# A change to a kernel

A Trainium2 kernel in raw Bass. Each change is traced through the code before it is run; then its result is given, and at the end why.

## The kernel

This version passes the check below. Parts that the changes do not touch are left out, as marked.

~~~python
from contextlib import ExitStack
import numpy as np
import concourse.bass as bass
from concourse import mybir
ALU = mybir.AluOpType
ACT = mybir.ActivationFunctionType
# ... lines 7 to 12 stand in the diff
NSTATE = 16
NTAP = 4
QC = P - NSTATE
HEADS, HDIM = 16, 16
HROW = 32
EXPERTS = 8
SP_MAX = 40.0
class Sem:
    def __init__(self, nc, ctx, name):
        self.handle = ctx.enter_context(nc.semaphore(name))
        self.count = 0
class Queue:
    def __init__(self, nc, ctx, name, engine):
        self.engine, self.waited = engine, {}
        self.sem = Sem(nc, ctx, "done_" + name)
    def wait(self, *marks):
        for m in marks:
            if m is None or self.waited.get(m[0], 0) >= m[1]:
                continue
            self.waited[m[0]] = m[1]
            self.engine.wait_ge(m[0].handle, m[1])
    def do(self, f):
        f(self.engine)
    def mark(self, f):
        self.sem.count += 1
        f(self.engine).then_inc(self.sem.handle, 1)
        return (self.sem, self.sem.count)
    def load(self, sem, f):
        sem.count += 16
        f(self.engine).then_inc(sem.handle, 16)
        return (sem, sem.count)
    def last(self):
        return (self.sem, self.sem.count) if self.sem.count else None
def build(nc, d, out, upto=3):
    B, S, D = d["x"].shape
    T = B * S
    NT, TB_, KD = T // P, S // P, D // P
# ... lines 50 to 53 left out
    NCH = -(-S // QC)
# ... lines 55 to 57 left out
    F = d["W1"].shape[1]
    FT = F // P
    with ExitStack() as ctx:
        pe, dve, act, pool, sp = (
# ... lines 62 to 64 left out
        def sb(c, name, shape, dt=F32):
            return c.enter_context(nc.sbuf_tensor(name, shape, dt))
        def sem(name):
            return Sem(nc, ctx, name)
        def load(name, dst, src, *after):
            sp.wait(*after)
            return sp.load(sem("ld_" + name), lambda e: e.dma_start(dst, src))
# ... lines 72 to 75 left out
        psum = ctx.enter_context(nc.psum_tensor("psum", [P, 8, 512], F32))
        ident = sb(ctx, "ident", [P, P])
        xm = sb(ctx, "xm", [P, NT, D])
# ... lines 79 to 82 left out
        ld_ident = load("ident", ident[:], d["ident"])
        ld_x = [load(f"x{b}", xm[:, b * TB_:(b + 1) * TB_, :], x_tok[:, b * TB_:(b + 1) * TB_, :]) for b in range(B)]
        m_eps = dve.mark(lambda e: e.memset(epst[:], EPS))
        def layernorm(b, src, src_marks, dst_free=None):
            tiles = range(b * TB_, (b + 1) * TB_)
            dve.wait(*src_marks)
            for t in tiles:
                dve.mark(lambda e, t=t: e.bn_stats(stat[:, t, 0:6], src[:, t, :]))
            dve.wait(dve.last())
            for t in tiles:
                m = dve.mark(lambda e, t=t: e.bn_aggr(stat[:, t, 6:8], stat[:, t, 0:6]))
            lo, hi = b * TB_, (b + 1) * TB_
            act.wait(m, m_eps)
            m = act.mark(lambda e: e.activation(stat[:, lo:hi, 8], stat[:, lo:hi, 7], ACT.Sqrt, bias=epst[:, 0:1]))
            dve.wait(m)
            m = dve.mark(lambda e: e.reciprocal(stat[:, lo:hi, 9], stat[:, lo:hi, 8]))
            dve.wait(m, dst_free)
            for t in tiles:
                m = dve.mark(lambda e, t=t: e.tensor_scalar(xm[:, t, :], src[:, t, :], stat[:, t, 6:7], stat[:, t, 9:10],
                                                            ALU.subtract, ALU.mult))
            return m
        with ExitStack() as mc:
# ... lines 105 to 117 left out
            xnT = sb(mc, "xnT", [P, KD, S])
# ... lines 119 to 132 left out
            NDA, NH = 3, 9
# ... lines 134 to 169 left out
            pe.wait(ld_ident)
            def front(k):
                l, b = items[k]
                par = k % 2
                me, old = done[k], done[k - 2] if k >= 2 else {}
                prev = done[k - 1] if k else {}
                t0 = b * TB_
                act.wait(stream[b], prev.get("xs_read"), m_eps)
# ... lines 178 to 181 left out
                m = act.mark(lambda e: e.activation(stat[:, t0:t0 + TB_, 8], stat[:, t0:t0 + TB_, 10], ACT.Sqrt,
                                                    scale=1.0 / D, bias=epst[:, 0:1]))
# ... lines 184 to 194 left out
                for kt in range(KD):
# ... lines 196 to 198 left out
                    dve.wait(m, prev.get("xnT_read"), wt["normw"])
# ... lines 200 to 202 left out
                def project(m8):
                    i, bk = xbank()
                    pe.wait(m_xn, wt["w_in", l])
# ... lines 206 to 210 left out
                for m4 in range(ET):
                    i, bk, m = project(m4)
                    yield
                    act.wait(m, *m_zero, prev.get("xraw_read"), prev.get("uw_read"), old.get("sz_read"), wt["w_cv"])
# ... lines 215 to 227 left out
                act.wait(m, old.get("xbs_read"), wt["vecs"], x_free[i])
# ... lines 229 to 244 left out
                act.wait(m, prev.get("dbc_read"))
# ... lines 246 to 254 left out
                dve.wait(m, wt["keep"], wt["carry_id"], old.get("bcol_read"), old.get("ccol_read"))
# ... lines 256 to 261 left out
                dve.wait(m, wt["toep"], prev.get("bend_read"))
                m_bend = dve.mark(lambda e: e.tensor_scalar(bend[:], bcol[:, par], toep[:, QC - 1:QC], None, ALU.mult))
                for m4 in range(ET):
# ... lines 265 to 268 left out
                    act.wait(m, old.get("delta_read"), me["conv"])
# ... lines 270 to 275 left out
                for part in range(2):
                    act.wait(m)
                    xr2 = xraw[:, 2 * part:2 * part + 2, NTAP - 1:]
                    m2 = act.mark(lambda e: e.activation(xr2, xr2, ACT.Exp))
                    act.wait(m2)
                    m2 = act.mark(lambda e: e.activation(xr2, xr2, ACT.Ln, bias=1.0))
# ... lines 282 to 284 left out
                for m4 in range(ET):
                    dve.wait(m2)
                    m = dve.mark(lambda e: e.tensor_tensor(delta[:, par, m4, :], delta[:, par, m4, :], xraw[:, m4, NTAP - 1:], ALU.max))
                    pool.wait(m, me["xbs"], *m_zero)
# ... lines 289 to 292 left out
                for c in range(NCH):
# ... lines 294 to 297 left out
                    act.wait(m, old.get("uT_read"))
# ... lines 299 to 312 left out
            def build_filter(k, g):
# ... lines 314 to 316 left out
                par = k % 2
# ... lines 318 to 322 left out
            dA_free, h_free = [None] * NDA, [None] * NH
            y_free = [None, None]
            ready_filter = {}
            def add_state(k, n, hs, t):
                par, me = k % 2, done[k]
# ... lines 328 to 331 left out
                if n == 0:
                    dve.wait(m, y_free[par], me["ccol"])
                    f = lambda e: e.tensor_scalar(yacc[:, par, t, :], bk, c, None, ALU.mult)
                else:
                    dve.wait(m, me["y", t])
# ... lines 337 to 344 left out
            def main(k, pend, side):
                l, b = items[k]
                par = k % 2
                me = done[k]
                for n in range(NSTATE):
# ... lines 350 to 356 left out
                    for et in range(ET):
                        i, bk = bank("v", 0, v_free)
                        pe.wait(m_f, me["uT"])
                        for c in range(NCH):
                            f = lambda e: e.matmul(bk[:, c * QC:c * QC + CH[c]], uT[:, par, c, et * P:(et + 1) * P],
                                                   filt[:, slot, c, n % GN, 0:CH[c]], start=True, stop=True)
                            m_v = pe.mark(f) if c == NCH - 1 else pe.do(f)
                        a = cnt["a"] % NDA
                        cnt["a"] += 1
                        act.wait(dA_free[a], me["delta"], m_aneg)
                        m_a = act.mark(lambda e: e.activation(dA[:, a, :], delta[:, par, et, :], ACT.Exp,
                                                              scale=aneg[:, l, et, n:n + 1]))
                        s = cnt["h"] % NH
                        cnt["h"] += 1
                        dve.wait(m_v, m_a, h_free[s])
                        m_h = dve.mark(lambda e: e.tensor_tensor_scan(hst[:, s, :], dA[:, a, :], bk, 0.0, ALU.mult, ALU.add))
# ... lines 373 to 386 left out
            def back(k):
                l, b = items[k]
                par = k % 2
                me = done[k]
                for et in range(ET):
                    i, bk = xbank()
                    pe.wait(*[me["y", t] for t in range(TB_)])
                    m = transpose4(bk, [yacc[:, par, t, et * P:(et + 1) * P] for t in range(TB_)])
                    yield
                    dve.wait(m, me["xbs"])
# ... lines 397 to 399 left out
                    pool.wait(m, me["sz"])
                    m_g = pool.mark(lambda e: e.tensor_tensor(sz[:, par, et, :], sz[:, par, et, :], xd, ALU.mult))
                y_free[par] = pe.last()
                me["xbs_read"] = m_g
                yield
                yield
                for t in range(TB_):
                    i, bk = xbank()
                    pe.wait(m_g, wt["w_out"])
                    for kt in range(ET):
                        f = lambda e: e.matmul(bk[:, 0:D], sz[:, par, kt, t * P:(t + 1) * P], w_out[:, l, kt, :],
                                               start=kt == 0, stop=kt == ET - 1)
                        m = pe.mark(f) if kt == ET - 1 else pe.do(f)
                    yield
                    dve.wait(m)
                    x_free[i] = dve.mark(lambda e: e.tensor_tensor(xm[:, b * TB_ + t, :], xm[:, b * TB_ + t, :], bk[:, 0:D], ALU.add))
                me["sz_read"] = pe.last()
                stream[b] = dve.last()
            def sides(k):
                for _ in range(ET):
                    yield
                if k:
                    yield from back(k - 1)
                if k + 1 < n_items:
                    yield from front(k + 1)
            for _ in front(0):
                pass
            ready_filter[0, 0] = build_filter(0, 0)
            pend = None
            for k in range(n_items):
                pend = main(k, pend, sides(k))
            for t in range(TB_):
                add_state(*pend, t)
            for _ in back(n_items - 1):
                pass
        phase_border()
        xres = sb(ctx, "xres", [P, NT, D])
        m_x1 = []
        for b in range(B):
            r = xres[:, b * TB_:(b + 1) * TB_, :]
            dve.wait(load(f"xres{b}", r, x_tok[:, b * TB_:(b + 1) * TB_, :]))
            m_x1.append(dve.mark(lambda e: e.tensor_tensor(r, r, xm[:, b * TB_:(b + 1) * TB_, :], ALU.add)))
# ... lines 442 to 447 stand in the diff
                w_o = sb(ac, "w_o", [P, HG, D])
                b_qk = sb(ac, "b_qk", [P, 2, HG])
                b_v = sb(ac, "b_v", [P, HEADS * HROW])
                b_o = sb(ac, "b_o", [P, D])
# ... lines 452 to 726 stand in the diff
    f = np.float32
    toep = np.zeros((P, QC), np.float64)
    toep[:NSTATE] = BETA ** (np.arange(QC) + 1)
    for s in range(QC):
        toep[NSTATE + s, s:] = BETA ** np.arange(QC - s)
    keep = (np.arange(P) >= NSTATE).astype(f)[:, None]
    n_chunks = -(-512 // QC)
    carry_id = np.zeros((P, n_chunks, NSTATE), f)
    carry_id[:NSTATE] = np.eye(NSTATE, dtype=f)[:, None, :]
    spread = np.zeros((P, P), f)
    for h in range(4):
        spread[HROW * h + HDIM, HROW * h:HROW * (h + 1)] = 1
    return {"toep": toep.astype(f), "keep": keep, "carry_id": carry_id, "spread": spread,
            "ident": np.eye(P, dtype=f), "iota": np.tile(np.arange(EXPERTS, dtype=f), (P, 1))}
def layouts(i):
    c = np.ascontiguousarray
# ... lines 743 to 748 left out
    def strips(w):
        k = w.shape[0]
        o = np.zeros((k, HEADS, HROW), f)
        o[:, :, :HDIM] = w.reshape(k, HEADS, HDIM)
        return o.reshape(k, HEADS * HROW)
    d = dict(shape_constants())
# ... lines 755 to 766 left out
    ctx = i["ctx_1024"].transpose(0, 2, 1)
# ... lines 768 to 770 left out
    d["w_v"] = tiles(strips(i["L0_xattn_Wv"].T))
# ... lines 772 to 777 left out
    d["w_o"] = tiles(strips(i["L0_xattn_Wo"]).T)
    d["w_g"] = tiles(i["L0_ffn_Wg"])
    d["up"] = c(np.moveaxis(tiles(np.concatenate([i["L0_ffn_Wu"], i["L0_ffn_W1"][None]])), 1, 0))
    d["down"] = c(np.moveaxis(tiles(np.concatenate([i["L0_ffn_Wd"], i["L0_ffn_W2"][None]])), 1, 0))
# ... lines 782 to 795 left out
~~~

## The check

Each version is built for the chip and then run in the instruction-level simulator with its race detector on. The run must end, and the outputs must be finite and agree with the reference within bounds. A version can fail by a data race, a semaphore race, a deadlock, NaN or inf, wrong values, a read of memory that it has not written, or a refusal by the build. The simulator fills memory that was never written with NaN and refuses most reads of bytes that still belong to an earlier tile.

## Change 1, to the kernel above

~~~diff
--- before.py
+++ after.py
@@ -7,6 +7,7 @@
 AX = mybir.AxisListType
 F32 = mybir.dt.float32
 U32 = mybir.dt.uint32
+F32R = mybir.dt.float32r
 P = 128
 BETA = 0.6
 EPS = 1e-5
@@ -442,6 +443,8 @@
         if upto >= 2:
             with ExitStack() as ac:
                 HG = HEADS // 4
+                UH = HEADS // 2
+                UG = UH // 4
                 w_q = sb(ac, "w_q", [P, KD, HG, P])
                 w_k = sb(ac, "w_k", [P, KD, HG, P])
                 w_v = sb(ac, "w_v", [P, KD, HEADS * HROW])
@@ -452,275 +455,380 @@
                 spread = sb(ac, "spread", [P, P])
                 ctxT = sb(ac, "ctxT", [P, 2, KD, S])
                 xnT = sb(ac, "axnT", [P, KD, S])
-                qT = sb(ac, "qT", [P, HG, S])
-                kT = sb(ac, "kT", [P, HG, S])
-                vt = sb(ac, "vt", [P, TB_, HEADS * HROW])
-                nm = sb(ac, "nm", [P, 2, TB_, P])
-                pT = sb(ac, "pT", [P, 3, 2, S])
+                flat = sb(ac, "flat", [P, 2, S])
+                part = sb(ac, "part", [P, 2, 2, UG, S], F32R)
+                qk = sb(ac, "qk", [P, 2, 2, UH, S], F32R)
+                vt = sb(ac, "vt", [P, 2, TB_, HEADS * HROW])
+                nmax = sb(ac, "nmax", [P, 2, TB_, UH])
+                nsplit = sb(ac, "nsplit", [P, 2, TB_, 2 * UH], F32R)
+                nrow = sb(ac, "nrow", [2 * UH, 2, S], F32R)
+                NPT = 2
+                pT = sb(ac, "pT", [P, NPT, 4, S])
                 oT = sb(ac, "oT", [P, HG, S])
-                rc = sb(ac, "rc", [P, 2, S])
+                rc = sb(ac, "rc", [P, S])
                 aw = {n: load(n, t[:], d[n]) for n, t in (("w_q", w_q), ("w_k", w_k), ("w_v", w_v), ("w_o", w_o),
                       ("b_qk", b_qk), ("spread", spread))}
                 aw["b_v"] = load("b_v", b_v[:], d["b_v"].partition_broadcast(P))
                 aw["b_o"] = load("b_o", b_o[:], d["b_o"].partition_broadcast(P))
                 ld_ctx = [load(f"ctx{b}", ctxT[:, b], d["ctxT"][b]) for b in range(2)]
-                m_nm = pool.mark(lambda e: e.memset(nm[:], 0.0))
+                s_strip = [sem("strips0"), sem("strips1")]
+                s_rows = [sem("rows0"), sem("rows1")]
                 pair_free, pv_free, one_free = [None] * 3, [None], [None]
-                pc = {"n": 0, "p": 0}
-                pT_free = [None] * 3
-                rc_free = [None, None]
-                kv_read = q_read = None
-                oT_read = None
-                ctx_read = [None, None]
-                nm_read = [None, None]
-                spb = [None, None]
-                for b in range(B):
-                    ln = layernorm(b, xres, [m_x1[b]], None)
-                    ms = []
-                    pe.wait(ld_ident, q_read)
-                    for kt in range(KD):
-                        pe.wait(ln, pv_free[0] if kt == 0 else one_free[0])
+                pc = {"n": 0, "p": 0, "f": 0}
+                pT_free, flat_free = [None] * NPT, [None, None]
+                ctx_read, vt_read, oT_read, xnT_read, rc_read = [None, None], [None, None], [None], [None], [None]
+                ud = [dict() for _ in range(2 * B)]
+                m_v, m_x2, m_div = [None] * B, [None] * B, {}
+                def one(f_list):
+                    pe.wait(one_free[0])
+                    for f in f_list[:-1]:
+                        pe.do(f)
+                    return pe.mark(f_list[-1])
+                def prepare(u):
+                    b, half = divmod(u, 2)
+                    cp, par, me = b % 2, u % 2, ud[u]
+                    prev, old = (ud[u - 1] if u else {}), (ud[u - 2] if u > 1 else {})
+                    if half == 0:
+                        ln = layernorm(b, xres, [m_x1[b]])
+                        yield
+                        yield
+                        for kt in range(KD):
+                            pe.wait(ln)
+                            m = one([lambda e, t=t: e.transpose(psum[:, 7, t * P:(t + 1) * P], xm[:, b * TB_ + t, kt * P:(kt + 1) * P], ident[:])
+                                     for t in range(TB_)])
+                            yield
+                            dve.wait(m, xnT_read[0])
+                            one_free[0] = me["xn"] = dve.mark(lambda e: e.tensor_copy(xnT[:, kt, :], psum[:, 7, :]))
+                    else:
+                        me["xn"] = prev["xn"]
+                    for g in range(UG):
+                        for which, w, src, ready in ((1, w_k, ctxT[:, cp], ld_ctx[b]), (0, w_q, xnT, me["xn"])):
+                            hg = half * UG + g
+                            pe.wait(aw["w_k"], aw["w_q"], ready)
+                            m = one([lambda e, kt=kt: e.matmul(psum[:, 7, :], w[:, kt, hg, :], src[:, kt, :], start=kt == 0, stop=kt == KD - 1)
+                                     for kt in range(KD)])
+                            yield
+                            z = pc["f"] % 2
+                            pc["f"] += 1
+                            dve.wait(m, aw["b_qk"], flat_free[z])
+                            one_free[0] = m = dve.mark(lambda e: e.tensor_scalar(flat[:, z, :], psum[:, 7, :], b_qk[:, which, hg:hg + 1], None, ALU.add))
+                            dve.wait(m, prev.get("part_read"))
+                            hi, lo = part[:, which, 0, g, :], part[:, which, 1, g, :]
+                            m = dve.mark(lambda e: e.tensor_copy(hi, flat[:, z, :]))
+                            dve.wait(m)
+                            flat_free[z] = m = dve.mark(lambda e: e.tensor_tensor(lo, flat[:, z, :], hi.bitcast(F32), ALU.subtract))
+                    if half:
+                        xnT_read[0] = pe.last()
+                    sp.wait(m, old.get("qk_read"))
+                    for which, order in ((1, (0, 1, 0, 1)), (0, (0, 0, 1, 1))):
+                        for i in range(4):
+                            for strip, p in enumerate(order):
+                                dst = qk[strip * HROW:(strip + 1) * HROW, par, which, i::4, :]
+                                src = part[i * HROW:(i + 1) * HROW, which, p, :, :]
+                                me["strips"] = sp.load(s_strip[par], lambda e: e.dma_start(dst.bitcast(F32), src.bitcast(F32)))
+                    me["part_read"] = me["strips"]
+                    if half == 0:
+                        for kv in range(TB_):
+                            pe.wait(aw["w_v"], ld_ctx[b])
+                            m = one([lambda e, kt=kt: e.matmul(psum[:, 7, :], ctxT[:, cp, kt, kv * P:(kv + 1) * P], w_v[:, kt, :],
+                                                               start=kt == 0, stop=kt == KD - 1) for kt in range(KD)])
+                            yield
+                            dve.wait(m, aw["b_v"], vt_read[cp])
+                            one_free[0] = m_v[b] = dve.mark(lambda e: e.tensor_tensor(vt[:, cp, kv, :], psum[:, 7, :], b_v[:], ALU.add))
+                    else:
+                        ctx_read[cp] = pe.last()
+                        if b + 2 < B:
+                            ld_ctx.append(load(f"ctx{b + 2}", ctxT[:, cp], d["ctxT"][b + 2], ctx_read[cp]))
+                def pair(mms):
+                    i = pc["n"] % 3
+                    pc["n"] += 1
+                    pe.wait(pair_free[i])
+                    pe.do(lambda e: mms[0](e, psum[:, 2 * i, :]))
+                    return i, pe.mark(lambda e: mms[1](e, psum[:, 2 * i + 1, :]))
+                def maxima(u):
+                    par, me = u % 2, ud[u]
+                    old = ud[u - 2] if u > 1 else {}
+                    q, k = qk[:, par, 0], qk[:, par, 1]
+                    for h in range(0, UH, 2):
                         for t in range(TB_):
-                            f = lambda e, t=t, kt=kt, b=b: e.transpose(psum[:, 6 + kt, t * P:(t + 1) * P], xm[:, b * TB_ + t, kt * P:(kt + 1) * P], ident[:])
-                            m = pe.mark(f) if t == TB_ - 1 else pe.do(f)
-                        act.wait(m, q_read)
-                        ms.append(act.mark(lambda e, kt=kt: e.copy(xnT[:, kt, :], psum[:, 6 + kt, :])))
-                    pv_free[0], one_free[0] = ms
-                    cp = b % 2
-                    pe.wait(*ms)
-                    for hg in range(HG):
-                        for which, w, src, dst in (("w_k", w_k, ctxT[:, cp], kT), ("w_q", w_q, xnT, qT)):
-                            pe.wait(aw[which], ld_ctx[b], one_free[0])
-                            for kt in range(KD):
-                                f = lambda e, kt=kt, w=w, src=src, hg=hg: e.matmul(psum[:, 7, :], w[:, kt, hg, :], src[:, kt, :],
-                                                                                   start=kt == 0, stop=kt == KD - 1)
-                                m = pe.mark(f) if kt else pe.do(f)
-                            q = int(which == "w_k")
-                            act.wait(m, aw["b_qk"], kv_read)
-                            one_free[0] = act.mark(lambda e, q=q, dst=dst, hg=hg: e.activation(dst[:, hg, :], psum[:, 7, :], ACT.Identity,
-                                                                                               bias=b_qk[:, q, hg:hg + 1]))
-                    m_qk = act.last()
-                    for kv in range(TB_):
-                        pe.wait(aw["w_v"], one_free[0])
-                        for kt in range(KD):
-                            f = lambda e, kt=kt, kv=kv, cp=cp: e.matmul(psum[:, 7, :], ctxT[:, cp, kt, kv * P:(kv + 1) * P], w_v[:, kt, :],
-                                                                        start=kt == 0, stop=kt == KD - 1)
-                            m = pe.mark(f) if kt else pe.do(f)
-                        dve.wait(m, aw["b_v"], kv_read)
-                        one_free[0] = m_v = dve.mark(lambda e, kv=kv: e.tensor_tensor(vt[:, kv, :], psum[:, 7, :], b_v[:], ALU.add))
-                    ctx_read[cp] = pe.last()
-                    if b + 2 < B:
-                        ld_ctx.append(load(f"ctx{b + 2}", ctxT[:, cp], d["ctxT"][b + 2], ctx_read[cp]))
-                    pe.wait(m_qk)
-                    def pair():
-                        i = pc["n"] % 3
-                        pc["n"] += 1
-                        pe.wait(pair_free[i])
-                        return i
-                    def maxima(hg):
-                        z = hg % 2
-                        for t in range(TB_):
+                            pe.wait(me["strips"])
+                            i, m = pair([lambda e, o, h=h + j: e.matmul(o, q[:, h, t * P:(t + 1) * P], k[:, h, :], start=True, stop=True)
+                                         for j in range(2)])
+                            dve.wait(m, old.get("nmax_read"))
+                            pair_free[i] = m = dve.mark(lambda e: e.tensor_reduce(nmax[:, par, t, h:h + 2], psum[:, 2 * i:2 * i + 2, :], AX.X,
+                                                                                  ALU.max, negate=True))
+                            if t % 2:
+                                yield
+                    dve.wait(m, old.get("nsplit_read"))
+                    m = dve.mark(lambda e: e.tensor_copy(nsplit[:, par, :, 0:UH], nmax[:, par]))
+                    dve.wait(m)
+                    m = dve.mark(lambda e: e.tensor_tensor(nsplit[:, par, :, UH:], nmax[:, par], nsplit[:, par, :, 0:UH].bitcast(F32), ALU.subtract))
+                    me["nmax_read"] = m
+                    yield
+                    pe.wait(m, ld_ident)
+                    m = one([lambda e, t=t: e.transpose(psum[0:2 * UH, 7, t * P:(t + 1) * P], nsplit[:, par, t, :].bitcast(F32), ident[:])
+                             for t in range(TB_)])
+                    me["nsplit_read"] = m
+                    yield
+                    dve.wait(m, old.get("rows"))
+                    one_free[0] = m = dve.mark(lambda e: e.tensor_copy(nrow[:, par, :], psum[0:2 * UH, 7, :]))
+                    sp.wait(m)
+                    for p in range(2):
+                        r = 2 * p * HROW + HDIM
+                        me["rows"] = sp.load(s_rows[par], lambda e: e.dma_start(qk[r:r + 1, par, 0, :, :].bitcast(F32),
+                                                                         nrow[p * UH:(p + 1) * UH, par, :].bitcast(F32)))
+                def weighted(u, side):
+                    b, half = divmod(u, 2)
+                    par, cp, me = u % 2, b % 2, ud[u]
+                    q, k = qk[:, par, 0], qk[:, par, 1]
+                    def values(g, kv, z, m_e):
+                        hg = half * UG + g
+                        pe.wait(m_e, m_v[b], pv_free[0])
+                        for i in range(4):
+                            c0 = (hg * 4 + i) * HROW
+                            f = lambda e: e.matmul(psum[i * HROW:(i + 1) * HROW, 6, :], vt[:, cp, kv, c0:c0 + HROW], pT[:, z, i, :],
+                                                   start=kv == 0, stop=kv == TB_ - 1, tile_position=(0, i * HROW))
+                            m = pe.mark(f) if i == 3 else pe.do(f)
+                        pT_free[z] = m
+                        if kv == TB_ - 1:
+                            dve.wait(m, oT_read[0])
+                            pv_free[0] = m_div[hg] = dve.mark(lambda e: e.tensor_copy(oT[:, hg, :], psum[:, 6, :]))
+                    def divide(g):
+                        hg = half * UG + g
+                        pe.wait(m_div[hg], aw["spread"])
+                        m = one([lambda e: e.matmul(psum[:, 7, :], spread[:], oT[:, hg, :], start=True, stop=True)])
+                        dve.wait(m, rc_read[0])
+                        one_free[0] = m = dve.mark(lambda e: e.reciprocal(rc[:], psum[:, 7, :]))
+                        dve.wait(m)
+                        m_div[hg] = rc_read[0] = dve.mark(lambda e: e.tensor_tensor(oT[:, hg, :], oT[:, hg, :], rc[:], ALU.mult))
+                    before = None
+                    for g in range(UG):
+                        for kv in range(TB_):
+                            z = pc["p"] % NPT
+                            pc["p"] += 1
                             for hp in range(2):
-                                i = pair()
-                                for j in range(2):
-                                    r = HROW * (2 * hp + j)
-                                    f = lambda e, i=i, j=j, r=r, t=t: e.matmul(psum[:, 2 * i + j, :], qT[r:r + HROW, hg, t * P:(t + 1) * P],
-                                                                               kT[r:r + HROW, hg, :], start=True, stop=True)
-                                    m = pe.mark(f) if j else pe.do(f)
-                                dve.wait(m, m_nm, nm_read[z])
-                                c0 = 2 * hp * HROW + HDIM
-                                pair_free[i] = dve.mark(lambda e, i=i, t=t, c0=c0, z=z: e.tensor_reduce(
-                                    nm[:, z, t, c0:c0 + HROW + 1:HROW], psum[:, 2 * i:2 * i + 2, :], AX.X, ALU.max, negate=True))
-                        pe.wait(pair_free[i], one_free[0])
-                        for t in range(TB_):
-                            f = lambda e, t=t, z=z: e.transpose(psum[:, 7, t * P:(t + 1) * P], nm[:, z, t, :], ident[:])
-                            m = pe.mark(f) if t == TB_ - 1 else pe.do(f)
-                        nm_read[z] = m
-                        dve.wait(m, m_qk)
-                        one_free[0] = dve.mark(lambda e: e.tensor_tensor(qT[:, hg, :], qT[:, hg, :], psum[:, 7, :], ALU.add))
-                        return one_free[0]
-                    def weighted(hg, m_max):
-                        pe.wait(m_max, m_v, pv_free[0])
-                        todo = []
-                        def values(kv, hp, p, m_e):
-                            pe.wait(m_e)
-                            for j in range(2):
-                                h = 2 * hp + j
-                                f = lambda e, j=j, h=h: e.matmul(
-                                    psum[h * HROW:(h + 1) * HROW, 6, :], vt[:, kv, (hg * 4 + h) * HROW:(hg * 4 + h + 1) * HROW],
-                                    pT[:, p, j, :], start=kv == 0, stop=kv == TB_ - 1, tile_position=(0, h * HROW))
-                                m = pe.mark(f) if j else pe.do(f)
-                            pT_free[p] = m
-                        for kv in range(TB_):
-                            for hp in range(2):
-                                i = pair()
-                                for j in range(2):
-                                    r = HROW * (2 * hp + j)
-                                    f = lambda e, i=i, j=j, r=r, kv=kv: e.matmul(psum[:, 2 * i + j, :], kT[r:r + HROW, hg, kv * P:(kv + 1) * P],
-                                                                                 qT[r:r + HROW, hg, :], start=True, stop=True)
-                                    m = pe.mark(f) if j else pe.do(f)
-                                p = pc["p"] % 3
-                                pc["p"] += 1
-                                act.wait(m, pT_free[p])
-                                pair_free[i] = m_e = act.mark(lambda e, i=i, p=p: e.activation(pT[:, p], psum[:, 2 * i:2 * i + 2, :], ACT.Exp,
-                                                                                            scale=HDIM ** -0.5))
-                                todo.append((kv, hp, p, m_e))
-                                if len(todo) > 1:
-                                    values(*todo.pop(0))
-                        while todo:
-                            values(*todo.pop(0))
-                        m = pe.last()
-                        dve.wait(m, oT_read)
-                        pv_free[0] = dve.mark(lambda e: e.tensor_copy(oT[:, hg, :], psum[:, 6, :]))
-                        m_o = pv_free[0]
-                        pe.wait(m_o, aw["spread"], one_free[0])
-                        m = pe.mark(lambda e: e.matmul(psum[:, 7, :], spread[:], oT[:, hg, :], start=True, stop=True))
+                                pe.wait(me["rows"])
+                                i, m = pair([lambda e, o, h=4 * g + 2 * hp + j: e.matmul(o, k[:, h, kv * P:(kv + 1) * P], q[:, h, :], start=True, stop=True)
+                                             for j in range(2)])
+                                act.wait(m, pT_free[z])
+                                pair_free[i] = m_e = act.mark(lambda e: e.activation(pT[:, z, 2 * hp:2 * hp + 2], psum[:, 2 * i:2 * i + 2, :], ACT.Exp,
+                                                                                     scale=HDIM ** -0.5))
+                            for _ in range(4):
+                                next(side, None)
+                            if before is not None:
+                                values(*before)
+                                if before[1] == TB_ - 1:
+                                    divide(before[0])
+                            before = (g, kv, z, m_e)
+                    me["qk_read"] = pe.last()
+                    values(*before)
+                    divide(UG - 1)
+                    for _ in side:
+                        pass
+                    if half:
+                        vt_read[cp] = pe.last()
+                def project_out(b):
+                    for t in range(TB_):
+                        pe.wait(aw["w_o"], *m_div.values())
+                        m = one([lambda e, hg=hg: e.matmul(psum[:, 7, 0:D], oT[:, hg, t * P:(t + 1) * P], w_o[:, hg, :], start=hg == 0, stop=hg == HG - 1)
+                                 for hg in range(HG)])
+                        dve.wait(m, aw["b_o"])
+                        r = xres[:, b * TB_ + t, :]
+                        one_free[0] = m = dve.mark(lambda e: e.tensor_tensor(r, r, psum[:, 7, 0:D], ALU.add))
                         dve.wait(m)
-                        one_free[0] = m = dve.mark(lambda e: e.reciprocal(rc[:, hg % 2, :], psum[:, 7, :]))
-                        dve.wait(m)
-                        return dve.mark(lambda e: e.tensor_tensor(oT[:, hg, :], oT[:, hg, :], rc[:, hg % 2, :], ALU.mult))
-                    mx = [maxima(0)]
-                    for hg in range(HG):
-                        if hg + 1 < HG:
-                            mx.append(maxima(hg + 1))
-                        m_n = weighted(hg, mx[hg])
-                    kv_read = q_read = pe.last()
-                    pe.wait(m_n, aw["w_o"])
-                    dve.wait(aw["b_o"])
-                    for t in range(TB_):
-                        pe.wait(one_free[0])
-                        for hg in range(HG):
-                            f = lambda e, t=t, hg=hg: e.matmul(psum[:, 7, 0:D], oT[:, hg, t * P:(t + 1) * P], w_o[:, hg, :],
-                                                               start=hg == 0, stop=hg == HG - 1)
-                            m = pe.mark(f) if hg == HG - 1 else pe.do(f)
-                        dve.wait(m)
-                        r = xres[:, b * TB_ + t, :]
-                        one_free[0] = m = dve.mark(lambda e, r=r: e.tensor_tensor(r, r, psum[:, 7, 0:D], ALU.add))
-                        dve.wait(m)
-                        m_x2 = dve.mark(lambda e, r=r: e.tensor_tensor(r, r, b_o[:], ALU.add))
-                    oT_read = pe.last()
+                        m_x2[b] = dve.mark(lambda e: e.tensor_tensor(r, r, b_o[:], ALU.add))
+                    oT_read[0] = pe.last()
+                def alternate(*parts):
+                    parts = list(parts)
+                    while parts:
+                        for g in list(parts):
+                            if next(g, g) is g:
+                                parts.remove(g)
+                            else:
+                                yield
+                NU = 2 * B
+                for _ in prepare(0):
+                    pass
+                for _ in alternate(maxima(0), prepare(1)):
+                    pass
+                for u in range(NU):
+                    side = [maxima(u + 1)] if u + 1 < NU else []
+                    weighted(u, alternate(*side))
+                    if u % 2:
+                        project_out(u // 2)
+                    if u + 2 < NU:
+                        for _ in prepare(u + 2):
+                            pass
             phase_border()
         if upto >= 3:
             with ExitStack() as fc:
                 w_g = sb(fc, "w_g", [P, KD, EXPERTS])
-                up = sb(fc, "up", [P, EXPERTS + 1, KD, F])
-                down = sb(fc, "down", [P, EXPERTS + 1, FT, D])
-                xnT = sb(fc, "fxnT", [P, 2, KD, S])
-                hT = sb(fc, "hT", [P, 2, FT, S])
+                raw = sb(fc, "raw", [P, 2, 2, KD * F])
+                wh = sb(fc, "wh", [P, 2, 2, KD * F], F32R)
+                wl = sb(fc, "wl", [P, 2, 2, KD * F], F32R)
+                xn = sb(fc, "xn", [P, 2, KD, S])
+                xh = sb(fc, "xh", [P, B, KD, S], F32R)
+                xl = sb(fc, "xl", [P, B, KD, S], F32R)
+                NHB = 2
+                h32 = sb(fc, "h32", [P, NHB, FT, S])
+                hh = sb(fc, "hh", [P, NHB, FT, S], F32R)
+                hl = sb(fc, "hl", [P, NHB, FT, S], F32R)
                 gate = sb(fc, "gate", [P, NT, 48])
                 gidx = sb(fc, "gidx", [P, NT, 8], U32)
                 iota = sb(fc, "iota", [P, EXPERTS])
-                fw = {n: load(n, t[:], d[n]) for n, t in (("w_g", w_g), ("iota", iota))}
-                for x in [EXPERTS] + list(range(EXPERTS)):
-                    fw["up", x] = load(f"up{x}", up[:, x], d["up"][x])
-                    fw["down", x] = load(f"down{x}", down[:, x], d["down"][x])
+                order = [EXPERTS] + list(range(EXPERTS))
+                raw_ld, raw_read, w_ready, w_read = {}, [None, None], {}, [None, None]
+                def load_expert(j):
+                    x, z = order[j], j % 2
+                    raw_ld[j] = [load(f"up{x}", raw[:, z, 0].rearrange("p (k f) -> p k f", k=KD), d["up"][x], raw_read[z]),
+                                 load(f"down{x}", raw[:, z, 1].rearrange("p (k f) -> p k f", k=FT), d["down"][x], raw_read[z])]
+                def split_expert(j):
+                    z = j % 2
+                    pool.wait(*raw_ld[j], w_read[z])
+                    for half in range(2):
+                        m = pool.mark(lambda e: e.tensor_copy(wh[:, z, half], raw[:, z, half]))
+                        pool.wait(m)
+                        m = pool.mark(lambda e: e.tensor_tensor(wl[:, z, half], raw[:, z, half], wh[:, z, half].bitcast(F32), ALU.subtract))
+                    w_ready[j] = raw_read[z] = m
+                ld_wg = load("w_g", w_g[:], d["w_g"])
+                ld_iota = load("iota", iota[:], d["iota"])
+                load_expert(0)
+                load_expert(1)
+                split_expert(0)
                 hid_free, out_free, tr_free = [None] * 4, [None] * 3, [None]
                 c3 = {"h": 0, "o": 0}
-                hT_free = [None, None]
+                h_free = [None] * NHB
                 xn_read = [None, None]
-                for b in range(B):
+                m_x, m_cw = [None] * B, [None] * B
+                m_res = [None] * NT
+                def normalise(b):
                     par = b % 2
-                    ln = layernorm(b, xres, [m_x2], None)
+                    ln = layernorm(b, xres, [m_x2[b]], None)
                     for kt in range(KD):
                         pe.wait(ln, tr_free[0])
                         for t in range(TB_):
-                            f = lambda e, t=t, kt=kt, b=b: e.transpose(psum[:, 7, t * P:(t + 1) * P], xm[:, b * TB_ + t, kt * P:(kt + 1) * P], ident[:])
+                            f = lambda e: e.transpose(psum[:, 7, t * P:(t + 1) * P], xm[:, b * TB_ + t, kt * P:(kt + 1) * P], ident[:])
                             m = pe.mark(f) if t == TB_ - 1 else pe.do(f)
-                        dve.wait(m, xn_read[par])
-                        tr_free[0] = dve.mark(lambda e, kt=kt, par=par: e.tensor_copy(xnT[:, par, kt, :], psum[:, 7, :]))
-                    m_xn = tr_free[0]
+                        act.wait(m, xn_read[par])
+                        tr_free[0] = m = act.mark(lambda e: e.copy(xn[:, par, kt, :], psum[:, 7, :]))
+                        dve.wait(m)
+                        m = dve.mark(lambda e: e.tensor_copy(xh[:, b, kt, :], xn[:, par, kt, :]))
+                        dve.wait(m)
+                        m_x[b] = dve.mark(lambda e: e.tensor_tensor(xl[:, b, kt, :], xn[:, par, kt, :], xh[:, b, kt, :].bitcast(F32), ALU.subtract))
+                def route(b):
+                    par = b % 2
                     lo, hi = b * TB_, (b + 1) * TB_
-                    pe.wait(m_xn, fw["w_g"])
+                    pe.wait(m_x[b], ld_wg)
                     for t in range(TB_):
                         for kt in range(KD):
-                            f = lambda e, t=t, kt=kt, par=par: e.matmul(psum[:, 7, t * EXPERTS:(t + 1) * EXPERTS],
-                                                                        xnT[:, par, kt, t * P:(t + 1) * P], w_g[:, kt, :],
-                                                                        start=kt == 0, stop=kt == KD - 1)
+                            f = lambda e: e.matmul(psum[:, 7, t * EXPERTS:(t + 1) * EXPERTS],
+                                                   xn[:, par, kt, t * P:(t + 1) * P], w_g[:, kt, :],
+                                                   start=kt == 0, stop=kt == KD - 1)
                             m = pe.mark(f) if (t, kt) == (TB_ - 1, KD - 1) else pe.do(f)
+                    xn_read[par] = m
                     lg = psum[:, 7, 0:TB_ * EXPERTS].rearrange("p (t x) -> p t x", x=EXPERTS)
-                    dve.wait(m, fw["iota"])
                     G = gate[:, lo:hi, :]
-                    m = dve.mark(lambda e, G=G, lg=lg: e.tensor_reduce(G[:, :, 40], lg, AX.X, ALU.max))
+                    bc = lambda c: G[:, :, c:c + 1].to_broadcast([P, TB_, EXPERTS])
+                    dve.wait(m, ld_iota)
+                    m = dve.mark(lambda e: e.tensor_reduce(G[:, :, 40], lg, AX.X, ALU.max))
                     dve.wait(m)
-                    for t in range(TB_):
-                        m = dve.mark(lambda e, t=t, lo=lo: e.tensor_scalar(gate[:, lo + t, 0:8], psum[:, 7, t * EXPERTS:(t + 1) * EXPERTS],
-                                                                           gate[:, lo + t, 40:41], None, ALU.subtract))
-                    tr_free[0] = m
+                    tr_free[0] = m = dve.mark(lambda e: e.tensor_tensor(G[:, :, 0:8], lg, bc(40), ALU.subtract))
                     act.wait(m)
-                    m = act.mark(lambda e, G=G: e.activation(G[:, :, 0:8], G[:, :, 0:8], ACT.Exp))
+                    m = act.mark(lambda e: e.activation(G[:, :, 0:8], G[:, :, 0:8], ACT.Exp))
                     dve.wait(m)
-                    m = dve.mark(lambda e, G=G: e.tensor_reduce(G[:, :, 41], G[:, :, 0:8], AX.X, ALU.add))
+                    m = dve.mark(lambda e: e.tensor_reduce(G[:, :, 41], G[:, :, 0:8], AX.X, ALU.add))
                     dve.wait(m)
-                    m = dve.mark(lambda e, G=G: e.reciprocal(G[:, :, 42], G[:, :, 41]))
+                    m = dve.mark(lambda e: e.reciprocal(G[:, :, 42], G[:, :, 41]))
+                    dve.wait(m)
+                    m = dve.mark(lambda e: e.tensor_tensor(G[:, :, 0:8], G[:, :, 0:8], bc(42), ALU.mult))
                     dve.wait(m)
                     for t in range(lo, hi):
-                        m = dve.mark(lambda e, t=t: e.tensor_scalar(gate[:, t, 0:8], gate[:, t, 0:8], gate[:, t, 42:43], None, ALU.mult))
+                        m = dve.mark(lambda e: e.max(gate[:, t, 8:16], gate[:, t, 0:8]))
                     dve.wait(m)
                     for t in range(lo, hi):
-                        m = dve.mark(lambda e, t=t: e.max(gate[:, t, 8:16], gate[:, t, 0:8]))
-                    dve.wait(m)
-                    for t in range(lo, hi):
-                        m = dve.mark(lambda e, t=t: e.max_index(gidx[:, t, :], gate[:, t, 8:16], gate[:, t, 0:8]))
-                    m2 = dve.mark(lambda e, G=G: e.tensor_tensor(G[:, :, 43], G[:, :, 8], G[:, :, 9], ALU.add))
+                        m = dve.mark(lambda e: e.max_index(gidx[:, t, :], gate[:, t, 8:16], gate[:, t, 0:8]))
+                    m2 = dve.mark(lambda e: e.tensor_tensor(G[:, :, 43], G[:, :, 8], G[:, :, 9], ALU.add))
                     dve.wait(m, m2)
-                    m = dve.mark(lambda e, G=G: e.reciprocal(G[:, :, 44], G[:, :, 43]))
-                    m2 = dve.mark(lambda e, G=G, lo=lo, hi=hi: e.tensor_copy(G[:, :, 46:48], gidx[:, lo:hi, 0:2]))
+                    m = dve.mark(lambda e: e.reciprocal(G[:, :, 44], G[:, :, 43]))
+                    m2 = dve.mark(lambda e: e.tensor_copy(G[:, :, 46:48], gidx[:, lo:hi, 0:2]))
                     dve.wait(m, m2)
-                    for t in range(lo, hi):
-                        m = dve.mark(lambda e, t=t: e.tensor_scalar(gate[:, t, 16:18], gate[:, t, 8:10], gate[:, t, 44:45], None, ALU.mult))
+                    m = dve.mark(lambda e: e.tensor_tensor(G[:, :, 16:18], G[:, :, 8:10], G[:, :, 44:45].to_broadcast([P, TB_, 2]), ALU.mult))
                     dve.wait(m)
                     for t in range(lo, hi):
                         for j in range(2):
-                            m = dve.mark(lambda e, t=t, j=j: e.tensor_scalar(gate[:, t, 24 + 8 * j:32 + 8 * j], iota[:],
-                                                                             gate[:, t, 46 + j:47 + j], gate[:, t, 16 + j:17 + j],
-                                                                             ALU.is_equal, ALU.mult))
+                            m = dve.mark(lambda e: e.tensor_scalar(gate[:, t, 24 + 8 * j:32 + 8 * j], iota[:],
+                                                                   gate[:, t, 46 + j:47 + j], gate[:, t, 16 + j:17 + j],
+                                                                   ALU.is_equal, ALU.mult))
                     dve.wait(m)
-                    m_cw = dve.mark(lambda e, G=G: e.tensor_tensor(G[:, :, 24:32], G[:, :, 24:32], G[:, :, 32:40], ALU.add))
-                    def hidden(x, z):
-                        pe.wait(fw["up", x])
-                        act.wait(hT_free[z])
+                    m_cw[b] = dve.mark(lambda e: e.tensor_tensor(G[:, :, 24:32], G[:, :, 24:32], G[:, :, 32:40], ALU.add))
+                def three(dst, ah, al, bh, bl, first, last):
+                    for n, (p, q) in enumerate(((ah, bh), (al, bh), (ah, bl))):
+                        f = lambda e: e.matmul(dst, p, q, start=first and n == 0, stop=last and n == 2)
+                        m = pe.mark(f) if last and n == 2 else pe.do(f)
+                    return m
+                def hidden(j, b, hz):
+                    z = j % 2
+                    pe.wait(w_ready[j], m_x[b])
+                    for ft in range(FT):
+                        i = c3["h"] % 4
+                        c3["h"] += 1
+                        pe.wait(hid_free[i])
+                        for kt in range(KD):
+                            w0 = kt * F + ft * P
+                            m = three(psum[:, i, :], wh[:, z, 0, w0:w0 + P], wl[:, z, 0, w0:w0 + P], xh[:, b, kt, :], xl[:, b, kt, :],
+                                      kt == 0, kt == KD - 1)
+                        act.wait(m, h_free[hz])
+                        hid_free[i] = m = act.mark(lambda e: e.activation(h32[:, hz, ft, :], psum[:, i, :], ACT.Gelu))
+                        dve.wait(m, h_free[hz])
+                        m = dve.mark(lambda e: e.tensor_copy(hh[:, hz, ft, :], h32[:, hz, ft, :]))
+                        dve.wait(m)
+                        m = dve.mark(lambda e: e.tensor_tensor(hl[:, hz, ft, :], h32[:, hz, ft, :], hh[:, hz, ft, :].bitcast(F32), ALU.subtract))
+                    return m
+                def outputs(j, b, hz, m_h):
+                    x, z = order[j], j % 2
+                    pe.wait(m_h)
+                    for t in range(TB_):
+                        i = c3["o"] % 3
+                        c3["o"] += 1
+                        pe.wait(out_free[i])
                         for ft in range(FT):
-                            i = c3["h"] % 4
-                            c3["h"] += 1
-                            pe.wait(hid_free[i])
-                            for kt in range(KD):
-                                f = lambda e, kt=kt, ft=ft, i=i, par=par: e.matmul(psum[:, i, :], up[:, x, kt, ft * P:(ft + 1) * P], xnT[:, par, kt, :],
-                                                                                   start=kt == 0, stop=kt == KD - 1)
-                                m = pe.mark(f) if kt else pe.do(f)
-                            act.wait(m)
-                            hid_free[i] = m = act.mark(lambda e, i=i, ft=ft: e.activation(hT[:, z, ft, :], psum[:, i, :], ACT.Gelu))
-                        return m
-                    def outputs(x, z, m_h):
-                        pe.wait(m_h, fw["down", x])
-                        for t in range(TB_):
-                            i = c3["o"] % 3
-                            c3["o"] += 1
-                            pe.wait(out_free[i])
-                            for ft in range(FT):
-                                f = lambda e, t=t, ft=ft, i=i: e.matmul(psum[:, 4 + i, 0:D], hT[:, z, ft, t * P:(t + 1) * P], down[:, x, ft, :],
-                                                                        start=ft == 0, stop=ft == FT - 1)
-                                m = pe.mark(f) if ft == FT - 1 else pe.do(f)
-                            r = xres[:, b * TB_ + t, :]
-                            dve.wait(m, xr[t], m_cw)
-                            if x == EXPERTS:
-                                g = lambda e, r=r, i=i: e.tensor_tensor(r, r, psum[:, 4 + i, 0:D], ALU.add)
-                            else:
-                                g = lambda e, r=r, i=i, t=t: e.scalar_tensor_tensor(out=r, in0=psum[:, 4 + i, 0:D],
-                                                                                    scalar=gate[:, lo + t, 24 + x:25 + x], in1=r,
-                                                                                    op0=ALU.mult, op1=ALU.add)
-                            xr[t] = out_free[i] = dve.mark(g)
-                        hT_free[z] = pe.last()
-                    xr = [None] * TB_
-                    order = [EXPERTS] + list(range(EXPERTS))
-                    mh = hidden(order[0], 0)
-                    for j, x in enumerate(order):
-                        nxt = hidden(order[j + 1], (j + 1) % 2) if j + 1 < len(order) else None
-                        outputs(x, j % 2, mh)
-                        mh = nxt
-                    xn_read[par] = pe.last()
+                            w0 = ft * D
+                            m = three(psum[:, 4 + i, 0:D], hh[:, hz, ft, t * P:(t + 1) * P], hl[:, hz, ft, t * P:(t + 1) * P],
+                                      wh[:, z, 1, w0:w0 + D], wl[:, z, 1, w0:w0 + D], ft == 0, ft == FT - 1)
+                        tt = b * TB_ + t
+                        r = xres[:, tt, :]
+                        if x == EXPERTS:
+                            dve.wait(m)
+                            g = lambda e: e.tensor_tensor(r, r, psum[:, 4 + i, 0:D], ALU.add)
+                        else:
+                            dve.wait(m, m_res[tt], m_cw[b])
+                            g = lambda e: e.scalar_tensor_tensor(out=r, in0=psum[:, 4 + i, 0:D], scalar=gate[:, tt, 24 + x:25 + x],
+                                                                 in1=r, op0=ALU.mult, op1=ALU.add)
+                        m_res[tt] = out_free[i] = dve.mark(g)
+                    h_free[hz] = pe.last()
+                stored = []
+                normalise(0)
+                steps = [(j, b) for j in range(len(order)) for b in range(B)]
+                before = None
+                for n, (j, b) in enumerate(steps):
+                    if b == 1 and j + 1 < len(order):
+                        split_expert(j + 1)
+                    if j == 0 and b + 1 < B:
+                        normalise(b + 1)
+                    m_h = hidden(j, b, n % NHB)
+                    if b == 1 and j + 2 < len(order):
+                        load_expert(j + 2)
+                    if j == 0:
+                        route(b)
+                    if before is not None:
+                        outputs(*before)
+                        if before[1] == B - 1:
+                            w_read[before[0] % 2] = pe.last()
+                    before = (j, b, n % NHB, m_h)
+                outputs(*before)
         s_out = sem("stored")
-        sp.wait(dve.last())
         for b in range(B):
+            sp.wait(m_res[(b + 1) * TB_ - 1] if upto >= 3 else dve.last())
             m = sp.load(s_out, lambda e, b=b: e.dma_start(out_tok[:, b * TB_:(b + 1) * TB_, :], xres[:, b * TB_:(b + 1) * TB_, :]))
         sp.wait(m)
 def shape_constants():
~~~

### Trace

**1. Hunks, in order.**
- `F32R` is a new dtype name.
- `UH` = 8 and `UG` = 2 are new. A unit is half of a batch's heads.
- The attention buffers become `flat`, `part`, `qk`, `nmax`, `nsplit`, `nrow`, a two-slot `pT`, and a single `rc`. `s_strip` and `s_rows` are new semaphores, two each.
- Attention becomes the generators `prepare` and `maxima`, plus `weighted` and `project_out`. PSUM pairs take banks 0-5, values bank 6, and every `one()` bank 7.
- Phase 3 streams the experts through `raw`, `wh` and `wl`, splits x and h into high and low parts, and loops expert-outer, batch-inner. Banks 0-3 hold hidden, 4-6 outputs, 7 transposes and router logits.
- The store waits on `m_res` per batch.

**2. Is the strip layout right?** `dst = qk[strip*32:.., par, which, i::4, :]` selects heads i and i+4, shape [32, 2, S]. The source `part[i*32:.., which, p, :, :]` has the same shape, with head = 4g+i. K strips hold hi, lo, hi, lo and Q strips hi, hi, lo, lo, so the K=128 product contains all four terms. The row copies go to r = 16 (p=0) and r = 80 (p=1), where the K strips are both hi. The maximum's two parts are therefore each multiplied by K's hi entry at strip row 16; its bias contents are in left-out lines. The replaced code put its maximum on the same strip row.

**3. Do the shared DMA semaphores race?** One unit issues 2·4·4 = 32 strip DMAs on `s_strip[par]`, and `me["strips"]` keeps the final count, 512 for unit 0. The Trainium skill's DMA page warns that a wait can be met early by a later DMA's partial completions, but here the wait is for the total of everything issued. Unit 2's DMAs come after `sp.wait(m, old.get("qk_read"))`, and unit 0's `qk_read` follows PE's `pe.wait(me["strips"])`. DVE's wait through `part_read` in `prepare(1)` also precedes unit 2's `m` on DVE. Rows: two DMAs per unit, waited at the total, and the next pair on that parity follows `dve.wait(m, old.get("rows"))`. Closed.

**4. Can the rows DMA collide with `maxima` reads of `qk`?** PE issues all maxima matmuls, DVE reduces them, PE transposes `nsplit`, DVE copies to `nrow`, and `sp.wait(m)` precedes the row writes. `weighted` waits `me["rows"]`. Ordered.

**5. Can `one()` be entered twice before an eviction?** `prepare` and `maxima` yield between `one(...)` and the DVE copy that sets `one_free[0]`, so another caller in that gap would take a stale mark.
- `alternate(maxima(0), prepare(1))`: `prepare(1)` has four `one()` calls and four yields, ending on its fifth step. `maxima(0)` yields 8 times in reductions, a ninth after `nsplit`, and calls `one()` in step 10. No overlap.
- `weighted(u)`: four `next(side)` per (g, kv). Steps 9 to 11 fall in the third iteration, consecutively. `divide` first runs at (1, 0), the fifth iteration.
- `prepare(u + 2)` runs alone.

The counts keep the gaps apart.

**6. Attention reuse, briefly.** `part` is rewritten after `prev.get("part_read")`. `vt` waits `vt_read[cp]`, `ctxT` waits `ctx_read`, `pT` waits `pT_free[z]`, `oT` waits `oT_read[0]`, and bank 6 waits `pv_free[0]`. The pair banks carry `pair_free[i]`, set before any yield. These hold.

**7. Operand legality.** Both matmul operands are `F32R` in each new product, and the DMAs bitcast both sides to F32, so no cast is asked of SP. Pool touches SBUF only. The row DMA pairs [1, 8, S] with [8, S]; element counts agree, and whether the builder demands equal ranks is not printed.

**8. Expert streaming, B = 2 run by hand.** `load_expert(0)`, `load_expert(1)` and `split_expert(0)` come first. Step (0,1) splits expert 1 into slot 1 and loads expert 2 into raw slot 0 after `raw_read[0]`. Step (1,0) runs outputs of (0,1) and sets `w_read[0]`. Step (1,1) splits expert 2 into slot 0 after it. The last step has no expert to prefetch. `h_free[hz]` from step n-2 is set during step n-1, before `hidden` of step n. All ordered.

**9. Bank 7 in phase 3.** Its users are `normalise` (PE transposes, ACT copy) and `route` (PE logits, two DVE reads). `normalise` opens with `pe.wait(ln, tr_free[0])`. `route` opens with `pe.wait(m_x[b], ld_wg)` and no `tr_free`. The removed code had `pe.wait(m_xn, fw["w_g"])` with `m_xn = tr_free[0]`. Is `m_x[b]` still recent enough?

The order at step (0,0) is `normalise(1)`, `hidden(0,0)`, `route(0)`:
- In `normalise(1)`'s last kt, PE transposes into bank 7, then ACT runs `e.copy(xn[:, 1, kt, :], psum[:, 7, :])`.
- `route(0)` then writes `psum[:, 7, t*8:(t+1)*8]` after waiting for `m_x[0]`. That mark belongs to `normalise(0)`, before this copy.

So `m_x[0]` does not cover ACT's read.

**10. Does `hidden(0,0)` supply the order?** PE waits `w_ready[0]` (Pool, after loads only), `m_x[0]`, and `hid_free[i]`. All four `hid_free` start as None. With FT ≤ 4, i runs over at most 0..3, each None, so PE takes nothing from ACT. With FT ≥ 5, the fifth tile waits an ACT Gelu mark queued behind the copy, which would order it. FT = F/128 is not printed. F = 1024 would need 96 KiB for `raw`, `wh`, `wl` and 96 KiB for `h32`, `hh`, `hl`; with `xn` 8, `xh` and `xl` 16, `xm` and `xres` 16 (B = 2, D = 256) that is 232 KiB, above the 224 KiB of a partition. F = 512, FT = 4, fits and is the natural size, so the order is missing.

**11. A second place.** `route(1)` follows `hidden(0,1)`. It waits `m_x[1]`, a DVE mark made before `route(0)`'s `tensor_reduce` and `tensor_tensor` of `lg`. With FT = 4, `hidden(0,1)` waits, apart from `w_ready[0]` and `m_x[1]`, only Gelu marks of `hidden(0,0)`, which precede `route(0)`'s ACT Exp. With B = 2 no `normalise` lies between. PE may thus overwrite the logits in bank 7 while DVE's reads are unordered. With B > 2, `normalise(2)` waits `tr_free`, but its own copy then stands as in step 9.

**12. Would timing hide it?** `hidden(0,0)` gives PE 24 matmuls before `route(0)`, so the copy probably finishes first and values may be right. The detector asks for an order, and no semaphore gives one. The Trainium skill's PSUM page also says bank sharing between engines must be semaphore-guarded by bank, since hardware does not arbitrate.

**13. Weighing.** Attention and the expert pipeline close. The missing `tr_free[0]` wait in `route` leaves ACT's read, then DVE's reads, unordered with PE writes to bank 7. It is independent of schedule if FT ≤ 4. The remaining doubts are FT and the builder's view of the row DMA's shapes. The forecast is a data race in phase 3 on PSUM bank 7.

Verdict before the run: it fails with a data race (chance of passing: 13 in 100).

### Result

The version failed with a data race.

~~~text
PsumBankConflict: PSUM bank conflict (core 0): PE WRITE(psum) and the earlier Activation READ(psum) both use PSUM bank 7, partitions 0-31, and nothing orders them: the earlier instruction is Activation instruction #999 and engine PE is only synchronized with Activation instructions through #998.
Prior Instruction I-14456 : ACT TensorCopy wait:S[done_tensor]>=1708 out=[dt.float32@xn_set+1536:[[2048, 128], [1, 512]]] in=[dt.float32@psum_set+3584:[[4096, 128], [1, 512]]]  update:S[done_scalar]++1
Current Instruction I-14511 :  PE Matmult wait:S[ld_w_g]>=16 out=[dt.float32@psum_set+3584:[[4096, 128], [1, 8]]] in=[dt.float32@w_g_set:[[16, 128], [1, 8]], dt.float32@xn_set:[[2048, 128], [1, 128]]] start_tensor_calc=True stop_tensor_calc=False tile_size=(128, 128) tile_position=(0, 0) 
~~~

## Trying a fix

Step 9 found it. Activation #999, I-14456, is `normalise(1)`'s last `e.copy` (`xn_set+1536`); I-14511 is `route(0)`'s first bank-7 matmul, with PE ordered only through #998. `route` must wait for `tr_free[0]`; that one wait also covers step 11's `route(1)`.

~~~diff
--- before.py
+++ after.py
@@ -719,5 +719,5 @@
                     par = b % 2
                     lo, hi = b * TB_, (b + 1) * TB_
-                    pe.wait(m_x[b], ld_wg)
+                    pe.wait(m_x[b], ld_wg, tr_free[0])
                     for t in range(TB_):
                         for kt in range(KD):
~~~

At `route(0)`, `tr_free[0]` is the mark of Activation #999; at `route(1)`, with B = 2, it is the DVE subtract, which follows the reduction of the same logits. Both marks are issued earlier, and neither depends on the waiting matmuls, so no cycle arises. No buffer or semaphore is added. The expert pipeline's waits for `h_free`, `w_read` and `raw_read` close on a recount. What remains is a hidden fault after this point, or the values of the split products missing their bounds. Chance of passing: 88 in 100.

The patched version passed the check.

The pass confirms that the wait closes the reported conflict and that no other fault the check looks for is left; the patched version was not run on a chip. The wait cures the fault, since PE now takes the bank's newest release. It gives up only an overlap that was never safe, and no part of the change. That it also closes step 11's case rests on the code: no run tested `route(1)` alone.

## Why change 1 failed

The rule, from the message and the Trainium skill's PSUM page, is that a bank × quadrant shared by two engines needs an order between their accesses. Before the change `m_xn = tr_free[0]` with `pe.wait(m_xn, fw["w_g"])` held it, and no later batch was normalised ahead of the logits.

On a chip an overlap would raise PSUM_COLLISION and can corrupt the read. Not run; `hidden(0,0)`'s matmuls make it unlikely each time, but nothing prevents it.

The trace in hindsight. The forecast before the run was right. Step 9 decided it: it names the copy, the write and the stale `m_x[0]` that leaves them unordered.

Step 7 is false in "Both matmul operands are `F32R` in each new product": `vt`, `pT`, `spread` and `oT` are plain F32, as are the projections in `prepare`. No harm followed.

Step 10 rested on a guess, F = 512 as "the natural size"; F is not printed. The result settles what mattered: FT is at most 4, since a fifth tile would have made PE wait for a Gelu queued after the copy.

Step 11's second fault, `route(1)` over `route(0)`'s logits, is likely real with B = 2, though no run showed it.

To carry over. When a change moves one batch's stage ahead of another batch's use of the same PSUM bank, check that each writer is ordered after the bank's latest release, here the mark in `tr_free[0]`, either by a wait for that mark or by another wait that implies it. A data mark such as `m_x[b]` may no longer imply it.
